# A change to a kernel

A Trainium2 kernel in raw Bass. Each change is traced through the code before it is run; then its result is given, and at the end why.

## The inputs

From the reference program:

~~~python
kernel_name = 'mk_adaln_d1_jaxref_r8_e18a4b'
~~~

The reference program's inputs, by name, type and shape:

~~~text
L0_attn_x: float32 [2, 1024, 256]
L0_attn_Wq: float32 [256, 256]
L0_attn_Wk: float32 [256, 256]
L0_attn_Wv: float32 [256, 256]
L0_attn_Wg1: float32 [256, 16]
L0_attn_Wg2: float32 [16, 256]
L0_attn_bg2: float32 [256]
L0_attn_Wgate: float32 [256, 256]
L0_attn_norm_w: float32 [16]
L0_attn_Wo: float32 [256, 256]
L0_ffn_gate_w: float32 [8, 256]
L0_ffn_expert_fc1: float32 [8, 176, 256]
L0_ffn_expert_fc2: float32 [8, 176, 256]
L0_ffn_expert_proj: float32 [8, 256, 176]
L0_ffn_shared_fc1: float32 [704, 256]
L0_ffn_shared_fc2: float32 [704, 256]
L0_ffn_shared_proj: float32 [256, 704]
L0_ffn_shared_gate_w: float32 [1, 256]
L0_c: float32 [2, 256]
L0_wmod: float32 [256, 1536]
~~~

## The kernel

This version passes the check below. Parts that the changes do not touch are left out, as marked.

~~~python
from contextlib import ExitStack
import concourse.bass as bass
from concourse import mybir
F32 = mybir.dt.float32
U32 = mybir.dt.uint32
I32 = mybir.dt.int32
ALU = mybir.AluOpType
ACT = mybir.ActivationFunctionType
AX_X = mybir.AxisListType.X
P = 128
BATCH, SEQ, HID = 2, 1024, 256
HEADS, HEAD = 16, 16
CHUNK = 64
# ... lines 14 to 16 left out
NE, TOPK, FE, FS = 8, 2, 176, 704
TOK = BATCH * SEQ
KC = HID // P
NTILE = TOK // P
BLK = 512
NBLK = TOK // BLK
BPB = SEQ // BLK
TPB = BLK // P
CPB = BLK // CHUNK
NPAIR = P // 32
FTS = (FS + P - 1) // P
ETILES = 39
ESLOTS = 40
EGRP = 8
# ... lines 31 to 36 stand in the diff
NOWHERE = 1 << 20
X_TOK, X_W0, X_BATCH, X_TURN, X_DW, X_NONE, X_EXP = range(HID, HX)
NROUT = NE + 1
SCALE = HEAD ** -0.5
SH_F = [(f * P, min(P, FS - f * P)) for f in range(FTS)]
BANKS = {("G", 0): 0, ("G", 1): 1, ("V", 0): 0, ("HT", 0): 1, ("HT", 1): 0, ("K", 0): 1, ("RT", 0): 0, ("K", 1): 2,
         ("Q", 0): 3, ("Q", 1): 1, ("V", 1): 0, ("KT", 0): 2, ("KT", 1): 3, ("XT", 0): 1, ("XT", 1): 0, ("WO", 0): 2,
         ("LR", 0): 3, ("WO", 1): 1, ("Z", 0): 2, ("Z", 1): 3}
def unit_order():
# ... lines 46 to 51 left out
    def part(kind, blk, i):
        turn(*([("SD", blk, i)] if kind == "D" else [("SA", blk, i)] + [("SB", blk, i)][:i < FTS - 1]))
    def fill(s, place):
        for kind, blk, i in FILL.get((s, place), ()):
            part(kind, blk, i)
# ... lines 57 to 96 left out
    for f in range(EARLY_UP, FTS):
        part("U", NBLK - 1, f)
# ... lines 99 to 114 left out
def free_dims(ap, dims):
    return bass.AP(ap.tensor, ap.offset, [list(ap.ap[0])] + [list(d) for d in dims])
def adaln_moe(nc, x, cT, wmod, wq, wk, wv, wg1, wg2, bg2, wgate, norm_w, wo,
              router, e_up, e_down, s_up, s_down, out):
    with ExitStack() as ctx:
        def sb(name, shape, dt=F32):
            return ctx.enter_context(nc.sbuf_tensor(name, shape, dt))
# ... lines 122 to 126 left out
        ys_dram = nc.dram_tensor("ys_tokens", (TOPK * TOK, HID), F32, kind="Internal").ap()
        work = [ps("work0", [P, 512]), ps("work1", [P, 512])]
        at_ps = [ps(f"at_ps{j}", [P, 512]) for j in range(NPAIR)]
        o_ps = [ps("o_even", [P, 512]), ps("o_odd", [P, 512])]
        x_sb = sb("x_sb", [P, NTILE, HID])
        xn = sb("xn", [P, TPB, HID])
        xn2 = sb("xn2", [P, TPB, HID])
        h2tok = sb("h2tok", [P, NTILE, HX])
        h2T = sb("h2T", [P, 2, KC, BLK])
        hT = sb("hT", [P, KC, BLK])
        tT = sb("tT", [P, BLK])
        lr_bias = sb("lr_bias", [P, 1])
# ... lines 139 to 147 stand in the diff
        def part(n):
            taken[0] += n
            assert taken[0] <= 12288
            return arena[:, taken[0] - n:taken[0]]
        qeo = part(KC * BLK * 2).rearrange("p (g c h l) -> p g c h l", g=KC, c=CPB, h=2)
        kh = part(KC * BLK).rearrange("p (g n) -> p g n", g=KC)
        qf = part(KC * BLK).rearrange("p (g n) -> p g n", g=KC)
        vpad = part(TPB * KC * NPAIR * 64).rearrange("p (t r w) -> p t r w", t=TPB, r=KC * NPAIR)
        tst = part(KC * CPB * 32).rearrange("p (g c n) -> p g c n", g=KC, c=CPB)
        atm = part(2 * NPAIR * 512).rearrange("p (a j n) -> p a j n", a=2, j=NPAIR)
        wmod_sb = hs[:, :, :].rearrange("p f n -> p (f n)").rearrange("p (k n) -> p k n", k=KC)
        atm_zero = atm[:, 0, :, :].rearrange("p j n -> p (j n)")[:, 0:4 * HX].rearrange("p (t c) -> p t c", c=HX)
        yin = arena[:, 0:NBLK * TOPK * TPB * HID].rearrange("p (q k t c) -> p q k t c", q=NBLK, k=TOPK, t=TPB)
# ... lines 161 to 171 stand in the diff
        f_all = sb("f_all", [P, KC, CPB])
        decay = sb("decay", [P, KC, 32, CPB])
        kv_in = sb("kv_in", [P, KC, 32, CPB])
        state = sb("state", [P, 2, KC, 32, CPB])
        carry = sb("carry", [P, KC, 32])
        tmask = sb("tmask", [P, KC, CPB, 32])
        sq = sb("sq", [P, 2, 512])
        yT = sb("yT", [P, KC, BLK])
        sg = sb("sg", [P, 2, KC, BLK])
        tmp = sb("tmp", [P, 2, HID])
        rows = sb("rows", [P, BATCH, 4, HID])
# ... lines 183 to 191 left out
        tot, incl, base = (yflat[:, i:i + P].rearrange("p (e t) -> p e t", e=NE) for i in (640, 768, 896))
        tge = sg[:, 1, 0, 0:ESLOTS * NE].rearrange("p (i e) -> p i e", e=NE)
        pprod = sg[:, 1, 1, 0:P].rearrange("p (t e) -> p t e", t=NTILE)
        wq_sb, wk_sb, wv_sb, wgate_sb, wo_sb = (sb(n, [P, KC, HID]) for n in
                                                ("wq_sb", "wk_sb", "wv_sb", "wgate_sb", "wo_sb"))
        wg1_sb = sb("wg1_sb", [P, KC, 32])
        wg2_sb = sb("wg2_sb", [P, HID])
# ... lines 199 to 202 left out
        sdn_sb = sb("sdn_sb", [P, FTS, HID])
        ident = sb("ident", [P, P])
# ... lines 205 to 209 left out
        causal = sb("causal", [P, 2 * NPAIR, CHUNK])
# ... lines 211 to 228 left out
        resets = sb("resets", [P, BLK])
        rowreset = sb("rowreset", [P, NE, NTILE])
        cnt_i = sb("cnt_i", [P, NE], I32)
        ntl_i = sb("ntl_i", [P, NE], I32)
        ntl = sb("ntl", [P, NE])
        tend = sb("tend", [P, NE])
        tstart = sb("tstart", [P, NE])
# ... lines 236 to 245 left out
        row_step, row_gain = sq[:, 0, 0:HID], sq[:, 1, :].rearrange("p (a n) -> p a n", a=2)
        yout = er_pos[:, :, :].rearrange("p a (t c) -> p a t c", t=2)
        ld_x = [sem(f"ld_x{i}") for i in range(NBLK)]
        ld_c, ld_mod, ld_wg, ld_wgate, ld_wv, ld_wk, ld_wq, ld_wo, ld_rout, ld_sh, ld_ex = (
            sem(n) for n in ("ld_c", "ld_mod", "ld_wg", "ld_wgate", "ld_wv", "ld_wk", "ld_wq",
                             "ld_wo", "ld_rout", "ld_sh", "ld_ex"))
# ... lines 252 to 277 left out
        xs_ready, ld_xt, xt_full, xT_ready, up_full, esilu_done, h_ready = (
            sem("xs_ready"), [sem(f"ld_xt{i}") for i in range(XPAIRS)], sem("xt_full"), sem("xT_ready"),
            sem("up_full"), sem("esilu_done"), sem("h_ready"))
        hTp_full, hTe_ready, down_full, y_out, ys_stored = (
            sem("hTp_full"), sem("hTe_ready"), sem("down_full"), sem("y_out"), [sem(f"ys_st{i}") for i in range(4)])
# ... lines 283 to 305 left out
        def bank(key):
            return (work + at_ps[2:])[BANK_OF[key]]
# ... lines 308 to 312 left out
            def did(self, ins):
                self.n += 1
                ins.then_inc(self.s, 1)
                return self.n
# ... lines 317 to 320 left out
        def _(sp):
            sp.dma_start(x_sb[:, 0:TPB, :], x[0:BLK, :].rearrange("(t p) c -> p t c", p=P)).then_inc(ld_x[0], 16)
            sp.dma_start(csb[:, :, :], cT).then_inc(ld_c, 16)
            sp.dma_start(wmod_sb[:, :, 0:2 * HID], wmod.rearrange("(k p) n -> p k n", p=P)[:, :, 0:2 * HID]
                         ).then_inc(ld_mod, 16)
            sp.dma_start(wmod_sb[:, :, 2 * HID:6 * HID], wmod.rearrange("(k p) n -> p k n", p=P)[:, :, 2 * HID:6 * HID]
                         ).then_inc(ld_modr, 16)
            sp.wait_ge(zero_ready, 3)
            sp.dma_start(wg1_sb[:, :, 0:LOWR], wg1.rearrange("(k p) n -> p k n", p=P)).then_inc(ld_wg, 16)
            for j in range(NPAIR):
                sp.dma_start(wg2_sb[32 * j:32 * j + LOWR, :], wg2).then_inc(ld_wg, 16)
            for j in range(0, NPAIR, 2):
                sp.dma_start(wg2_sb[32 * j + LOWR:32 * j + LOWR + 1, :], bg2.rearrange("(a n) -> a n", a=1)
                             ).then_inc(ld_wg, 16)
            for w_sb, w, s in ((wgate_sb, wgate, ld_wgate), (wv_sb, wv, ld_wv), (wk_sb, wk, ld_wk),
                               (wq_sb, wq, ld_wq)):
                sp.dma_start(w_sb[:, :, :], w.rearrange("(k p) n -> p k n", p=P)).then_inc(s, 16)
            for i in range(1, NBLK):
                sp.dma_start(x_sb[:, i * TPB:(i + 1) * TPB, :],
                             x[i * BLK:(i + 1) * BLK, :].rearrange("(t p) c -> p t c", p=P)).then_inc(ld_x[i], 16)
            sp.dma_start(wo_sb[:, :, :], wo.rearrange("(k p) n -> p k n", p=P)).then_inc(ld_wo, 16)
            for h in range(P // HEAD):
                sp.dma_start(nw_sb[h * HEAD:(h + 1) * HEAD, :],
                             norm_w.rearrange("(p a) -> p a", a=1)).then_inc(ld_wo, 16)
            sp.dma_start(rout_sb[:, :, :], router.rearrange("(k p) n -> p k n", p=P)).then_inc(ld_rout, 16)
            for k in range(KC):
                up_rows = s_up[k * P:(k + 1) * P, :].rearrange("p (a f) -> p a f", a=2)
                sp.dma_start(sup_sb[:, k, :, :], up_rows[:, :, 0:(FTS - 1) * P]).then_inc(ld_sh, 16)
                sp.dma_start(sup_tail[:, k, :].rearrange("p (a f) -> p a f", a=2),
                             up_rows[:, :, (FTS - 1) * P:FS]).then_inc(ld_sh, 16)
            sp.dma_start(sdn_sb[:, 0:FTS - 1, :],
                         s_down[0:(FTS - 1) * P, :].rearrange("(f p) n -> p f n", p=P)).then_inc(ld_sh, 16)
            sp.dma_start(sdn_sb[0:FS - (FTS - 1) * P, FTS - 1, :], s_down[(FTS - 1) * P:FS, :]).then_inc(ld_sh, 16)
            sp.wait_ge(zero_ready, 5)
            for i in range(ESLOTS // 4):
                sp.dma_start(xs_dram[i * BLK:(i + 1) * BLK, :].rearrange("(t p) c -> p t c", p=P),
                             atm_zero).then_inc(xs_zero, 16)
            sp.wait_ge(set_used, 2 * NBLK)
            for e in range(NE):
# ... lines 360 to 365 stand in the diff
                             xs_dram[bass.ds(q * (2 * P), 2 * P), :].rearrange("(t p) c -> p t c", p=P)
                             ).then_inc(ld_xt[slot], 16)
            for q in range(XPAIRS):
                load_pair(q, q)
            with sp.Fori(0, ESLOTS // EGRP - 1) as grp:
                for u in range(XPAIRS):
                    sp.wait_ge(xt_full, grp * EGRP + 2 * u + 2)
                    sp.wait_ge(goal_ready, grp * EGRP + 2 * u + 2)
                    load_pair(grp * XPAIRS + u + XPAIRS, u)
            for j, s in enumerate(ys_stored):
                sp.wait_ge(s, 16 * len(range(j, ETILES, 4)))
            for q in range(NBLK):
                for k in range(TOPK):
                    r0 = k * TOK + q * BLK
                    sp.dma_start(yin[:, q, k, :, :], ys_dram[r0:r0 + BLK, :].rearrange("(t p) c -> p t c", p=P)
                                 ).then_inc(ld_y[q], 16)
            for t in range(NTILE):
                sp.wait_ge(comb_done, t + 1)
                sp.dma_start(out[t * P:(t + 1) * P, :], x_sb[:, t, :]).then_inc(out_stored[t % TPB], 16)
            for s in out_stored:
                sp.wait_ge(s, 16 * (NTILE // TPB))
        @block.gpsimd
        def _(pool):
# ... lines 389 to 392 left out
            steps.did(g.memset(lr_bias[:, :], 0.0))
            g.memset(eps_c[:, :], EPS).then_inc(zero_ready, 1)
            steps.did(g.memset(ident[:, :], 0.0))
            steps.sync()
            g.affine_select(out=ident[:, :], in_=ident[:, :], compare_op=ALU.not_equal, fill=1.0,
                            base=0, pattern=[[-1, P]], channel_multiplier=1).then_inc(ident_ready, 1)
# ... lines 399 to 404 stand in the diff
                                      base=0, pattern=[[1, P]], channel_multiplier=-1))
            bd_v = bd16[:, :].rearrange("p (h v) -> p h v", v=HEAD)
            steps.did(g.affine_select(out=bd_v, in_=bd_v, compare_op=ALU.is_ge, fill=0.0,
                                      base=0, pattern=[[-HEAD, P // HEAD], [0, HEAD]], channel_multiplier=1))
            steps.sync()
            steps.did(g.affine_select(out=bd_v, in_=bd_v, compare_op=ALU.is_ge, fill=0.0,
                                      base=HEAD - 1, pattern=[[HEAD, P // HEAD], [0, HEAD]], channel_multiplier=-1))
            for e in range(2):
                half = causal[CHUNK * e:CHUNK * (e + 1), :, :]
                steps.sync()
                steps.did(g.affine_select(out=half, in_=half, compare_op=ALU.is_ge, fill=0.0,
                                          base=0, pattern=[[0, 2 * NPAIR], [1, CHUNK]], channel_multiplier=-1))
# ... lines 417 to 422 left out
            steps.did(g.memset(resets[:, :].rearrange("p (c l) -> p c l", l=CHUNK)[:, :, 0:1], 0.0))
# ... lines 424 to 432 left out
            for j in range(NPAIR):
                q = slice(32 * j, 32 * j + 32)
                steps.did(g.tensor_scalar(pmask[q, :], bd16[q, 32 * j:32 * j + 32], float(HEAD), None, ALU.mult))
                steps.sync()
            g.tensor_scalar(qsel[:, :], pmask[:, :].rearrange("p (h v) -> p h v", v=HEAD)[:, :, 0], SCALE, None,
                            ALU.mult).then_inc(const_pool, 1)
# ... lines 439 to 444 left out
            for s in range(NBLK + 1):
                if s >= 1:
                    b = s - 1
                    for e in range(2):
# ... lines 449 to 452 left out
                        g.tensor_tensor(m, m, tokens_of_chunks(sg[:, b % 2, :, :], e), ALU.mult).then_inc(m_ready, 1)
                if s < NBLK:
# ... lines 455 to 461 left out
                    k = steps.did(g.tensor_tensor(f_all[:, :, :], f_base[:, :, :], f_last[:, :, :], ALU.mult))
# ... lines 463 to 466 left out
                    steps.did(g.tensor_tensor(
                        tmask[:, :, :, :], f_base[:, :, :].unsqueeze(3).broadcast_to([P, KC, CPB, 32]),
                        free_dims(pmask[:, :], [[0, KC], [0, CPB], [1, 32]]), ALU.mult))
# ... lines 470 to 472 left out
                    ins = g.tensor_tensor(
                        tst[:, :, 1:CPB, :], state[:, s % 2, :, :, 0:CPB - 1].rearrange("p g v c -> p g c v"),
                        tmask[:, :, 1:CPB, :], ALU.mult)
                    if not first:
                        steps.did(ins)
                        steps.sync()
                        ins = g.tensor_tensor(tst[:, :, 0, :], state[:, 1 - s % 2, :, :, CPB - 1],
                                              tmask[:, :, 0, :], ALU.mult)
# ... lines 481 to 485 left out
            for k in range(TOPK):
                for t in range(NTILE):
                    g.indirect_dma_start(out=xs_dram, out_offset=bass.IndirectOffsetOnAxis(ap=pos_u[:, k, t:t + 1], axis=0),
                                         in_=h2tok[:, t, :], in_offset=None).then_inc(xs_ready, 16)
            pool.wait_ge(texp1_ready, 1)
            def goals(q):
# ... lines 492 to 499 left out
                steps.did(g.tensor_tensor(turned[:, slot, :, :], xt[:, slot, :, X_TURN:X_NONE + 1],
                                          second[:, slot, :].unsqueeze(2).broadcast_to([P, 2, 3]), ALU.mult))
# ... lines 502 to 507 left out
            def put_rows(q):
                for u in range(min(2, ETILES - 2 * q)):
                    i = 2 * q + u
                    pool.wait_ge(y_out, i + 1)
                    g.indirect_dma_start(out=ys_dram, out_offset=bass.IndirectOffsetOnAxis(ap=goal_u[:, i:i + 1], axis=0),
                                         in_=yout[:, q % 2, u, :], in_offset=None, bounds_check=TOPK * TOK - 1,
                                         oob_is_err=False).then_inc(ys_stored[i % 4], 16)
            goals(0)
            goals(1)
            for q in range(EPAIRS):
# ... lines 518 to 523 stand in the diff
                wait_unit(act, ("SD", blk - 1, 1))
            wait_unit(act, ("SA", blk, f))
            a.activation(hs[0:m, f, :], bank(("SA", blk, f))[0:m, :], ACT.Silu).then_inc(silu_done, 1)
        @block.scalar
        def _(act):
            a = nc.scalar
            steps = Steps(act, act_step)
            act.wait_ge(ld_c, 16)
            a.activation(csil[:, :, :], csb[:, :, :], ACT.Silu).then_inc(csil_ready, 1)
# ... lines 533 to 544 left out
            def evac_mod_rows(b, h):
                act.wait_ge(modr_full, 2 * b + h + 1)
                a.activation(rows[:, b, 2 * h:2 * h + 2, :].rearrange("p a n -> p (a n)"),
                             (o_ps if b else at_ps)[h][:, :], ACT.Copy).then_inc(modr_ready, 1)
# ... lines 549 to 556 left out
            def sgate_exp(b):
                act.wait_ge(logit_ready, b + 1)
                a.activation(sgate_e[:, b * TPB:(b + 1) * TPB], logits[:, b * TPB:(b + 1) * TPB, NE], ACT.Exp,
                             scale=-1.0).then_inc(sge_ready, 1)
            def evac_v(s, jj):
                wait_unit(act, ("V", s, jj))
                for t in range(2):
                    ins = a.activation(free_dims(vpad[:, 2 * jj + t, 0, 0:1], [[64, KC * NPAIR], [48, 2], [1, HEAD]]),
                                       bank(("V", s, jj))[:, t * HID:(t + 1) * HID]
# ... lines 566 to 594 left out
            def gate_exps(s):
                for gr in range(KC):
# ... lines 597 to 599 left out
                    a.activation(er_neg[:, gr, :], gk[:, gr, :], ACT.Exp, scale=-1.0 / GATE_NORM).then_inc(neg_ready, 1)
                for gr in range(KC):
                    a.activation(er_pos[:, gr, :], gk[:, gr, :], ACT.Exp, scale=1.0 / GATE_NORM).then_inc(pos_ready, 1)
# ... lines 603 to 606 left out
                a.activation(f_last[:, :, :], gk[:, :, :].rearrange("p g (c l) -> p g c l", c=CPB)[:, :, :, CHUNK - 1],
                             ACT.Exp, scale=1.0 / GATE_NORM).then_inc(fac_ready, 1)
            def out_squares(b):
                act.wait_ge(set_used, 2 * b + 2)
                for e in range(2):
                    if b >= 1:
                        act.wait_ge(y_ready, 2 * b)
                    a.activation(sq[:, e, :], o_ps[e][:, :], ACT.Square).then_inc(sq_ready, 1)
            def out_rms(b):
                for e in range(2):
                    act.wait_ge(ms_full, 2 * b + e + 1)
                    a.activation(sq[:, e, :], at_ps[e][:, :], ACT.Ln, bias=eps_c[:, 0:1]).then_inc(mln_done, 1)
# ... lines 619 to 627 left out
            for s in range(NBLK + 1):
# ... lines 629 to 634 left out
                if s < NBLK:
                    if s >= 2:
                        act.wait_ge(m_ready, 2 * (s - 1))
                    for gr in range(KC):
                        wait_unit(act, ("G", s, gr))
                        a.activation(sg[:, s % 2, gr, :], bank(("G", s, gr))[:, :], ACT.Silu).then_inc(sg_ready, 1)
# ... lines 641 to 699 left out
            silu_tables()
            fill(NBLK, "top2")
            fill(NBLK, "scatter")
            def evac_rows(i, u):
                act.wait_ge(xt_full, i + 1)
# ... lines 705 to 713 stand in the diff
            def odd_rows(q, w, e):
# ... lines 715 to 721 stand in the diff
                e = [act.snap(r, min_val=0, max_val=NE - 1) for r in ereg]
                for u in range(tiles):
                    expert_silu(i0 + u, u)
                    if u % 2:
                        if first and u < 4:
# ... lines 727 to 729 left out
                    if not (last and u + 2 >= tiles):
# ... lines 731 to 734 left out
            group(ESLOTS - EGRP, ESLOTS // 2 - XPAIRS, tiles=ETILES - ESLOTS + EGRP, last=True)
            for f in range(EARLY_UP, FTS):
                silu_up(act, a, NBLK - 1, f)
        def routing_a(dve, v, steps):
# ... lines 739 to 742 left out
            for k in range(TOPK):
                steps.did(v.tensor_tensor(onehot[:, k, :, :], iota_f[:, 0:NE].unsqueeze(1).broadcast_to([P, NTILE, NE]),
                                          topf[:, k, :].unsqueeze(2).broadcast_to([P, NTILE, NE]), ALU.is_equal))
            steps.sync()
            v.tensor_tensor(picked[:, :, :], onehot[:, 0, :, :], onehot[:, 1, :, :], ALU.add).then_inc(picked_ready, 1)
            v.tensor_tensor(dlog[:, :, :], logits[:, :, 0:NE], top8[:, :, 0:1].broadcast_to([P, NTILE, NE]),
# ... lines 749 to 757 left out
            steps.did(v.tensor_tensor(pw[:, :, :], pw[:, :, :], prec[:, :].unsqueeze(2).broadcast_to([P, NTILE, TOPK]), ALU.mult))
# ... lines 759 to 762 left out
        def routing_b(dve, v, steps):
            dve.wait_ge(rank_full, 1)
            te = at_ps[2][:, P:2 * P].rearrange("p (t e) -> p e t", t=NTILE)
            v.tensor_copy(tot[:, :, :], te).then_inc(rank_read, 1)
            dve.wait_ge(rank_read, 1)
            steps.did(v.tensor_tensor_scan(incl[:, :, :].rearrange("p e t -> p (e t)"),
                                           rowreset[:, :, :].rearrange("p e t -> p (e t)"),
                                           tot[:, :, :].rearrange("p e t -> p (e t)"), 0.0, ALU.mult, ALU.add))
# ... lines 771 to 778 left out
            steps.did(v.tensor_tensor_scan(tend[:, :], ones[:, 0:NE], ntl[:, :], 0.0, ALU.mult, ALU.add))
            steps.sync()
            steps.did(v.tensor_tensor(tstart[:, :], tend[:, :], ntl[:, :], ALU.subtract))
            steps.did(v.tensor_tensor(tge[:, :, :], iota_f[:, :].unsqueeze(2).broadcast_to([P, ESLOTS, NE]),
                                      tend[:, :].unsqueeze(1).broadcast_to([P, ESLOTS, NE]), ALU.is_ge))
            steps.sync()
            steps.did(v.tensor_reduce(texp[:, :], tge[:, :, :], AX_X, ALU.add))
            steps.did(v.tensor_scalar(tstart[:, :], tstart[:, :], float(P), None, ALU.mult))
            steps.sync()
            v.tensor_scalar(texp_u[:, :], texp[:, :], float(NE - 1), None, ALU.min).then_inc(texp_ready, 1)
            v.tensor_scalar(texp1[:, :], texp[:, :], 1.0, None, ALU.add).then_inc(texp1_ready, 1)
            steps.did(v.tensor_tensor(base[:, :, :], base[:, :, :], tstart[:, :].unsqueeze(2).broadcast_to([P, NE, NTILE]), ALU.add))
            steps.sync()
            v.tensor_tensor(posf[:, :, :], at_ps[2][:, 0:P].rearrange("p (t e) -> p t e", t=NTILE),
                            base[:, :, :].rearrange("p e t -> p t e"), ALU.add).then_inc(rank_read, 1)
            dve.wait_ge(rank_read, 2)
            for k in range(TOPK):
                steps.did(v.tensor_tensor(pprod[:, :, :], onehot[:, k, :, :], posf[:, :, :], ALU.mult))
# ... lines 797 to 801 left out
        def _(dve):
# ... lines 803 to 812 left out
            def ln_rows(which, n, dst, tile0, last_sem):
                dve.wait_ge(ln_rstd[which], n)
                steps.did(v.scalar_tensor_tensor(out=nmr[:, which, :], in0=mv[:, which, :, 0], scalar=-1.0,
                                                 in1=rstd[:, which, :], op0=ALU.mult, op1=ALU.mult))
                steps.sync()
                for t in range(TPB):
                    ins = v.tensor_scalar(dst[:, t, :], x_sb[:, tile0 + t, :], rstd[:, which, t:t + 1],
                                          nmr[:, which, t:t + 1], ALU.mult, ALU.add)
# ... lines 821 to 834 left out
            def finish_mod_rows(b):
                dve.wait_ge(modr_ready, 2 * b + 2)
                for w in (GA, GB):
                    gv = rows[:, b, w, :]
                    steps.did(v.tensor_scalar(sgn, gv, 0.0, 2.0, ALU.is_ge, ALU.mult))
                    steps.did(v.tensor_scalar(mag, gv, -1.0, None, ALU.mult))
# ... lines 841 to 845 left out
                    steps.did(v.scalar_tensor_tensor(out=gv, in0=sgn, scalar=-1.0, in1=mag, op0=ALU.add, op1=ALU.mult))
# ... lines 847 to 849 left out
            def scale_wo():
                dve.wait_ge(ld_wo, 16 * 9)
                for k in range(KC):
                    steps.did(v.tensor_scalar(wo_sb[:, k, :], wo_sb[:, k, :], nw_sb[:, 0:1], None, ALU.mult))
                steps.sync()
                v.engine_nop().then_inc(rows_ready, 1)
            def mult_up(blk, f):
# ... lines 857 to 863 left out
                v.tensor_tensor(hs[0:m, f, :], linear, hs[0:m, f, :], ALU.mult).then_inc(hs_ready, 1)
# ... lines 865 to 905 left out
            def z_min(s):
# ... lines 907 to 909 left out
                for gr in range(KC):
                    wait_unit(dve, ("Z", s, gr))
                    dve.wait_ge(zabs_done, 2 * s + gr + 1)
                    v.tensor_scalar(gk[:, gr, :], bank(("Z", s, gr))[:, :], 0.0, None, ALU.min).then_inc(zmin_done, 1)
            def log_gate(s, gr):
                dve.wait_ge(zln_done, s + 1)
                dve.wait_ge(zmin_done, 2 * s + gr + 1)
                steps.did(v.tensor_tensor(gk[:, gr, :], gk[:, gr, :], za[:, gr, :], ALU.subtract))
                steps.sync()
                starts = gk[:, gr, :].rearrange("p (c l) -> p c l", c=CPB)[:, :, 0]
# ... lines 920 to 923 left out
                v.tensor_tensor_scan(gk[:, gr, :], resets[:, :], gk[:, gr, :], 0.0,
                                     ALU.mult, ALU.add).then_inc(r_ready, 1)
            def mask_scores(n):
                if n >= 2:
                    dve.wait_ge(set_used, n - 1)
                for j in range(NPAIR):
                    dve.wait_ge(at_full, NPAIR * n + j + 1)
                    v.copy_predicated(atm[:, n % 2, j, :], causal[:, :, :].bitcast(U32).rearrange("p r l -> p (r l)"),
                                      at_ps[j][:, :]).then_inc(atm_ready, 1)
            def h2_rows(b):
                ln_rows(1, b + 1, xn2, b * TPB, None)
                steps.sync()
                ht = h2tok[:, b * TPB:(b + 1) * TPB, 0:HID]
                bc = [rows[:, b // BPB, w, :].unsqueeze(1).broadcast_to([P, TPB, HID]) for w in (CB1, SB_)]
                steps.did(v.tensor_tensor(xn2[:, :, :], xn2[:, :, :], bc[0], ALU.mult))
                steps.sync()
                v.tensor_tensor(ht, xn2[:, :, :], bc[1], ALU.add).then_inc(h2tok_ready, 1)
            def gated_out(b):
                for e in range(2):
                    dve.wait_ge(m_ready, 2 * b + e + 1)
                    ov = o_ps[e][:, :].rearrange("p (g t l) -> p g t l", g=KC, t=TPB)
                    yv = yT[:, :, :].rearrange("p g (t h l) -> p g t h l", t=TPB, h=2)[:, :, :, e, :]
                    v.tensor_tensor(yv, ov, sq[:, e, :].rearrange("p (g t l) -> p g t l", g=KC, t=TPB),
                                    ALU.mult).then_inc(y_ready, 1)
            def add_out(b, jj):
                wait_unit(dve, ("WO", b, jj))
                steps.sync()
                ga2 = rows[:, b // BPB, GA, :].unsqueeze(1).broadcast_to([P, 2, HID])
                v.tensor_tensor(tmp[:, :, :], bank(("WO", b, jj))[:, :].rearrange("p (t c) -> p t c", t=2), ga2,
                                ALU.mult).then_inc(woev_done, 1)
# ... lines 954 to 957 left out
            def next_state(s):
# ... lines 959 to 962 left out
                for e in range(2):
                    dve.wait_ge(kv_full, 2 * s + e + 1)
                    fl = f_last[:, :, :].rearrange("p g (t h) -> p g t h", h=2)[:, :, :, e]
                    v.tensor_tensor(kv_v[:, :, :, e, :], at_ps[e][:, 0:256].rearrange("p (g t v) -> p g t v", g=KC, t=TPB),
                                    fl.unsqueeze(3).broadcast_to([P, KC, TPB, 32]), ALU.mult).then_inc(kvin_ready, 1)
                dve.wait_ge(kvin_ready, 2 * s + 2)
                dve.wait_ge(decay_ready, 2 * s + 2)
                if s % BPB:
                    steps.did(v.tensor_tensor(carry[:, :, :], state[:, 1 - s % 2, :, :, CPB - 1],
                                              f_all[:, :, 0:1].broadcast_to([P, KC, 32]), ALU.mult))
# ... lines 973 to 977 left out
                v.tensor_tensor_scan(state[:, s % 2, :, :, :].rearrange("p g v c -> p (g v c)"),
                                     decay[:, :, :, :].rearrange("p g v c -> p (g v c)"),
                                     kv_in[:, :, :, :].rearrange("p g v c -> p (g v c)"), 0.0,
                                     ALU.mult, ALU.add).then_inc(state_ready, 1)
            dve.wait_ge(const_pool, 1)
            z_min(0)
            for s in range(NBLK + 1):
# ... lines 985 to 1009 left out
                if s < NBLK:
                    for gr in range(KC):
                        wait_unit(dve, ("K", s, gr))
                        dve.wait_ge(neg_ready, 2 * s + gr + 1)
                        v.tensor_tensor(kh[:, gr, :], bank(("K", s, gr))[:, :], er_neg[:, gr, :], ALU.mult).then_inc(kh_ready, 1)
# ... lines 1015 to 1020 left out
                if s + 1 < NBLK:
                    dve.wait_ge(ln_rstd[0], s + 2)
                    v.scalar_tensor_tensor(out=nmr[:, 0, :], in0=mv[:, 0, :, 0], scalar=-1.0, in1=rstd[:, 0, :],
                                           op0=ALU.mult, op1=ALU.mult).then_inc(nmr_ready, 1)
                if s < NBLK:
                    for gr in range(KC):
                        wait_unit(dve, ("Q", s, gr))
                        dve.wait_ge(pos_ready, 2 * s + gr + 1)
                        for h_ in range(2):
                            v.scalar_tensor_tensor(
                                out=qeo[:, gr, :, h_, :], in0=bank(("Q", s, gr))[:, :].rearrange("p (c l) -> p c l", c=CPB),
                                scalar=qsel[:, h_:h_ + 1], in1=er_pos[:, gr, :].rearrange("p (c l) -> p c l", c=CPB),
                                op0=ALU.mult, op1=ALU.mult).then_inc(qeo_ready, 1)
# ... lines 1034 to 1051 left out
            evac_logits(NBLK - 1)
            top_two(NBLK - 1)
            sgate_of(NBLK - 1)
            routing_a(dve, v, steps)
            routing_b(dve, v, steps)
            fill(NBLK, "top2")
# ... lines 1058 to 1068 stand in the diff
                dve.wait_ge(goal_ready, i + 2)
                for t in range(2):
                    v.scalar_tensor_tensor(out=row_gain[:, t, :], in0=row_step, scalar=goal[:, (u // 2) % XPAIRS, t, 2:3],
                                           in1=rows[:, 0, GB, :], op0=ALU.mult, op1=ALU.add).then_inc(gain_ready, 1)
            def evac_y(i0, q0, u):
                dve.wait_ge(down_full, q0 + u // 2 + 1)
                dve.wait_ge(gain_ready, i0 + u + 2 - u % 2)
                v.scalar_tensor_tensor(out=yout[:, (u // 2) % 2, u % 2, :], in0=work[u % 2][:, 0:HID],
                                       scalar=goal[:, (u // 2) % XPAIRS, u % 2, 1:2], in1=row_gain[:, u % 2, :],
                                       op0=ALU.mult, op1=ALU.mult).then_inc(y_out, 1)
# ... lines 1079 to 1082 left out
            def group(i0, q0, tiles=EGRP, first=False):
                for u in range(0, tiles, 2):
# ... lines 1085 to 1088 left out
                    if u + 1 < tiles:
# ... lines 1090 to 1103 left out
            group(ESLOTS - EGRP, ESLOTS // 2 - XPAIRS, tiles=ETILES - ESLOTS + EGRP)
# ... lines 1105 to 1129 left out
        def shared_up(pe, t_, begin, blk, f):
            if blk == 0 and f == 0:
                pe.wait_ge(ld_sh, 16 * (2 * KC + 2))
            f0, m = SH_F[f]
            if f == FTS - 1:
                o = begin(("SA", blk, f))
                for k in range(KC):
                    ins = t_.matmul(o[:, :], sup_tail[:, k, :], h2T_of[blk][:, k, :],
# ... lines 1138 to 1140 left out
            for kind, w in (("SA", 0), ("SB", 1)):
                o = begin((kind, blk, f))
                for k in range(KC):
                    ins = t_.matmul(o[0:m, :], sup_sb[:, k, w, f0:f0 + m], h2T_of[blk][:, k, :],
                                    start=(k == 0), stop=(k == KC - 1))
                ins.then_inc(unit_full, 1)
        def shared_down(pe, t_, begin, blk, jj):
            pe.wait_ge(hs_ready, FTS * (blk + 1))
            o = begin(("SD", blk, jj))
            for t in range(2):
                tk = slice((2 * jj + t) * P, (2 * jj + t + 1) * P)
                for f, (_, m) in enumerate(SH_F):
                    ins = t_.matmul(o[:, t * HID:(t + 1) * HID], hs[0:m, f, tk], sdn_sb[0:m, f, :],
# ... lines 1154 to 1156 left out
        def _(pe):
            t_ = nc.tensor
# ... lines 1159 to 1163 left out
            def project(key, w, gr, rhs, between=lambda: None):
                o = begin(key)
                for k in range(KC):
                    ins = t_.matmul(o[:, :], w[:, k, gr * P:(gr + 1) * P], rhs[:, k, :],
# ... lines 1168 to 1174 left out
            for w in range(2):
                for h in range(KC):
                    for k in range(KC):
                        c0 = w * HID + h * P
                        ins = t_.matmul(o[:, (w * KC + h) * BATCH:(w * KC + h + 1) * BATCH], wmod_sb[:, k, c0:c0 + P],
# ... lines 1180 to 1182 left out
            def mod_rows(b, h):
                pe.wait_ge(ld_modr, 16)
                o = (o_ps if b else at_ps)[h]
                for k in range(KC):
                    ins = t_.matmul(o[:, :], csil_b[:, k, b, :], wmod_sb[:, k, (h + 1) * 512:(h + 2) * 512],
# ... lines 1188 to 1190 left out
            def score(n, q, j):
                tl, gr = q // KC, q % KC
                r = slice(32 * j, 32 * j + 32)
                for e in range(2):
                    c = 4 * (n % 2) + 2 * tl + e
                    ins = t_.matmul(at_ps[j][CHUNK * e:CHUNK * (e + 1), q * P:(q + 1) * P],
                                    kh[r, gr, c * CHUNK:(c + 1) * CHUNK],
# ... lines 1198 to 1294 left out
            def mean_squares(b):
                for e in range(2):
                    pe.wait_ge(sq_ready, 2 * b + e + 1)
                    t_.matmul(at_ps[e][:, :], bd16[:, :], sq[:, e, :], start=True, stop=True).then_inc(ms_full, 1)
# ... lines 1299 to 1305 left out
            def project_out(b, jj):
# ... lines 1307 to 1310 left out
                for t in range(2):
                    tk = slice((2 * jj + t) * P, (2 * jj + t + 1) * P)
                    for k in range(KC):
                        ins = t_.matmul(o[:, t * HID:(t + 1) * HID], yT[:, k, tk], wo_sb[:, k, :],
                                        start=(k == 0), stop=(k == KC - 1))
                ins.then_inc(unit_full, 1)
            def key_values(s, e):
# ... lines 1318 to 1324 left out
                ks = slice(CHUNK * e, CHUNK * (e + 1))
                for gr in range(KC):
                    for t in range(TPB):
                        reg = slice((gr * TPB + t) * 32, (gr * TPB + t + 1) * 32)
                        for j in range(NPAIR):
                            r = slice(32 * j, 32 * j + 32)
                            ins = t_.matmul(at_ps[e][r, reg], ktok[ks, t, gr, r],
# ... lines 1332 to 1424 left out
            t_.matmul(at_ps[2][:, 0:P], tri[:, :], pv, start=True, stop=True)
            t_.matmul(at_ps[2][:, P:2 * P], ones[:, :], pv, start=True, stop=True).then_inc(rank_full, 1)
            fill(NBLK, "scatter")
            def rows_T(i, u):
# ... lines 1429 to 1431 left out
                for k in range(KC):
                    ins = t_.transpose(at_ps[u % 2][:, k * P:(k + 1) * P], xt[:, u // 2, u % 2, k * P:(k + 1) * P],
                                       ident[:, :])
# ... lines 1435 to 1440 left out
            def up(i, u, e):
                pe.wait_ge(xT_ready, i + 1)
                at_least(pe, h_ready, i, -1)
                for k in range(KC):
                    ins = t_.matmul(at_ps[2 + u % 2][:, 0:2 * FE], xT[:, u % 2, k * P:(k + 1) * P],
                                    eup[:, bass.ds(e, 1), k, :].rearrange("p a n -> p (a n)"), start=(k == 0), stop=(k == KC - 1))
                ins.then_inc(up_full, 1)
# ... lines 1448 to 1472 stand in the diff
            def fetch_experts(i0):
                pe.load(ereg, texp_u[0:1, bass.ds(i0, EGRP)])
            eprev = [pe.alloc_register(f"expert_prev{u}") for u in range(2)]
            def group(i0, q0, before=None, tiles=EGRP, last=False):
                e = [pe.snap(r, min_val=0, max_val=NE - 1) for r in ereg]
# ... lines 1478 to 1482 left out
                for u in range(0, tiles, 2):
                    up(i0 + u, u, e[u])
                    if not (last and u + 2 >= tiles):
                        rows_T(i0 + u + 2, (u + 2) % EGRP)
                    pair_behind(lambda i, q, w, _: hid_T(i, q, w), u)
                    if u + 1 < tiles:
                        up(i0 + u + 1, u + 1, e[u + 1])
                        if not (last and u + 3 >= tiles):
                            rows_T(i0 + u + 3, (u + 3) % EGRP)
                    pair_behind(down, u)
                    if u == 0:
                        for r, v_ in zip(eprev, e[-2:]):
                            pe.reg_mov(r, v_)
                        if not last:
                            fetch_experts(i0 + EGRP)
# ... lines 1498 to 1504 stand in the diff
            fetch_experts(0)
            rows_T(0, 0)
            rows_T(1, 1)
            group(0, 0)
            with pe.Fori(1, ESLOTS // EGRP - 1) as grp:
                group(grp * EGRP, grp * XPAIRS, before=previous())
            group(ESLOTS - EGRP, ESLOTS // 2 - XPAIRS, before=previous(), tiles=ETILES - ESLOTS + EGRP, last=True)
            hid_T(ETILES - 1, EPAIRS - 1, XPAIRS - 1, tiles=1)
            down(ETILES - 1, EPAIRS - 1, XPAIRS - 1, previous()[0:1], tiles=1)
            pe.wait_ge(y_out, ETILES)
            for f in range(EARLY_UP, FTS):
                shared_up(pe, t_, begin, NBLK - 1, f)
            for jj in range(2):
                shared_down(pe, t_, begin, NBLK - 1, jj)
def kernel(**inputs):
# ... lines 1520 to 1523 left out
    arrays = {
        "x": v["L0_attn_x"].reshape(TOK, HID),
        "cT": v["L0_c"].reshape(BATCH, KC, P).transpose(2, 1, 0),
        "wmod": np.concatenate([v["L0_wmod"][:, i * HID:(i + 1) * HID] for i in (0, 1, 2, 3, 4, 5)], axis=1),
# ... lines 1528 to 1532 left out
        "e_down": v["L0_ffn_expert_proj"].transpose(0, 2, 1),
# ... lines 1534 to 1542 left out
    out = nc.dram_tensor("out_rows", (TOK, HID), F32, kind="ExternalOutput").ap()
    adaln_moe(nc, out=out, **args)
    r = run_bass_kernel_spmd(nc, [data], core_ids=[0])
    return r.results[0]["out_rows"].reshape(BATCH, SEQ, HID)
~~~

## The check

Each version is built for the chip and then run in the instruction-level simulator with its race detector on. The run must end, and the outputs must be finite and agree with the reference within bounds. A version can fail by a data race, a semaphore race, a deadlock, NaN or inf, wrong values, a read of memory that it has not written, or a refusal by the build. The simulator fills memory that was never written with NaN and refuses most reads of bytes that still belong to an earlier tile. The race detector takes semaphore waits and drains, with what follows from them, as order. Queue order serves between TensorE's matmuls and transposes, except in the row-tile case below; on another engine it does not order a compute instruction's write after an earlier compute instruction's read, whatever the distance. It also counts as data races, when nothing orders them, two engines on one PSUM bank and 32-partition quadrant, reads included; two matmuls from different row tiles of one tiling mode into one bank and quadrant; and two Pool instructions in which different Q7 cores both read or both write the same 16 partitions, the cores being counted from each operand's start partition. A wait on an engine's compute instruction covers its earlier compute instructions. Most reads of SBUF or PSUM bytes last written under another tensor's name are refused, padding included.

## Change 1, to the kernel above

~~~diff
--- before.py
+++ after.py
@@ -31,6 +31,8 @@
 EPAIRS = (ETILES + 1) // 2
 FE0 = P
 FE1 = FE - FE0
+ODD0 = P + CHUNK
+EPW = ODD0 + FE
 XPAIRS = EGRP // 2
 XS_ROWS = ESLOTS * P
 HX = HID + 7
@@ -139,9 +141,10 @@
         za = sb("za", [P, KC, BLK])
         h2T_of = [h2T[:, 0, :, :], h2T[:, 1, :, :], za[:, :, :], hT[:, :, :]]
         ktok = xn2[:, :, :].rearrange("p t (g c) -> p t g c", g=KC)
-        gk = sb("gk", [P, KC, BLK])
+        gate_pair = sb("gate_pair", [P, 2, KC, BLK])
+        gk, er_neg = gate_pair[:, 0, :, :], gate_pair[:, 1, :, :]
+        edn_odd = gate_pair[:, :, :, :].rearrange("p a k (e n) -> p (a k e) n", n=HID)
         er_pos = sb("er_pos", [P, KC, BLK])
-        er_neg = sb("er_neg", [P, KC, BLK])
         hs = sb("hs", [P, FTS, BLK])
         arena = sb("arena", [P, 12288])
         taken = [0]
@@ -161,11 +164,11 @@
         taken[0] = 0
         eup = part(NE * KC * 2 * FE).rearrange("p (e k n) -> p e k n", e=NE, k=KC)
         edn = part(2 * NE * HID).rearrange("p (k e n) -> p k e n", e=NE, k=2)
-        edn_odd = xn2[:, 0:2, :]
+        tail_odd = xn2[:, 0:2, :]
         xt = h2tok[:, 0:EGRP, :].rearrange("p (a t) c -> p a t c", t=2)
         xT = part(2 * KC * P).rearrange("p (a n) -> p a n", a=2)
-        esil = part(4 * FE).rearrange("p (a n) -> p a n", a=4)
-        hTe = part(2 * 4 * P).rearrange("p (a n) -> p a n", a=2)
+        hTe = part(2 * 3 * P).rearrange("p (a n) -> p a n", a=2)
+        esil = part(2 * EPW).rearrange("p (a n) -> p a n", a=2)
         gbase = sb("gbase", [P, KC, CPB])
         f_base = sb("f_base", [P, KC, CPB])
         f_last = sb("f_last", [P, KC, CPB])
@@ -360,6 +363,7 @@
                 sp.dma_start(eup[:, e, :, :], e_up[e].rearrange("(k p) n -> p k n", p=P)).then_inc(ld_ex, 16)
             sp.dma_start(edn[:, 0, :, :], e_down[:, 0:FE0, :].rearrange("e p n -> p e n")).then_inc(ld_ex, 16)
             sp.dma_start(edn[0:FE1, 1, :, :], e_down[:, FE0:FE, :].rearrange("e p n -> p e n")).then_inc(ld_ex, 16)
+            sp.dma_start(edn_odd, e_down[:, FE1:FE, :].rearrange("e p n -> p e n")).then_inc(ld_ex, 16)
             sp.wait_ge(xs_ready, 16 * TOPK * NTILE)
             def load_pair(q, slot):
                 sp.dma_start(xt[:, slot, :, :],
@@ -399,6 +403,7 @@
             for m in (ones, tri, bd16, causal):
                 steps.did(g.memset(m[:, :] if m is not causal else m[:, :, :], 1.0 if m is not bd16 else 1.0 / HEAD))
             steps.did(g.memset(rowreset[:, :, :], 1.0))
+            steps.did(g.memset(esil[:, :, FE:ODD0], 0.0))
             steps.did(g.memset(resets[:, :], 1.0))
             steps.sync()
             steps.did(g.affine_select(out=tri[:, :], in_=tri[:, :], compare_op=ALU.is_gt, fill=0.0,
@@ -518,6 +523,8 @@
                 if q + 2 < EPAIRS:
                     goals(q + 2)
                 put_rows(q)
+        def hidden(u):
+            return esil[:, (u // 2) % 2, (u % 2) * ODD0:(u % 2) * ODD0 + FE]
         def silu_up(act, a, blk, f):
             m = SH_F[f][1]
             if blk >= 1 and f == 0:
@@ -705,9 +712,9 @@
                 a.activation(xT[:, u % 2, :], at_ps[u % 2][:, 0:KC * P], ACT.Copy).then_inc(xT_ready, 1)
             def expert_silu(i, u):
                 act.wait_ge(up_full, i + 1)
-                a.activation(esil[:, u % 4, :], at_ps[2 + u % 2][:, 0:FE], ACT.Silu).then_inc(esilu_done, 1)
+                a.activation(hidden(u), at_ps[2 + u % 2][:, 0:FE], ACT.Silu).then_inc(esilu_done, 1)
             act.wait_ge(texp_ready, 1)
-            act.wait_ge(ld_ex, 16 * (NE + 2))
+            act.wait_ge(ld_ex, 16 * (NE + 3))
             ereg = [act.alloc_register(f"odd_expert{u}") for u in range(EGRP)]
             evac_rows(0, 0)
             evac_rows(1, 1)
@@ -715,7 +722,7 @@
                 act.wait_ge(down_full, q - 1)
                 copy_odd_rows(w, e)
             def copy_odd_rows(w, e):
-                a.activation(edn_odd[CHUNK:CHUNK + FE1, w % 2, :], edn[0:FE1, 1, bass.ds(e, 1), :].rearrange("p a n -> p (a n)"),
+                a.activation(tail_odd[CHUNK:CHUNK + FE1, w % 2, :], edn[0:FE1, 0, bass.ds(e, 1), :].rearrange("p a n -> p (a n)"),
                              ACT.Copy).then_inc(odd_ready, 1)
             def group(i0, q0, tiles=EGRP, first=False, last=False):
                 act.load(ereg, texp_u[0:1, bass.ds(i0, EGRP)])
@@ -1058,11 +1065,10 @@
             fill(NBLK, "scatter")
             def expert_h(i, u):
                 dve.wait_ge(esilu_done, i + 1)
-                v.tensor_tensor(esil[:, u % 4, :], at_ps[2 + u % 2][:, FE:2 * FE], esil[:, u % 4, :],
-                                ALU.mult).then_inc(h_ready, 1)
+                v.tensor_tensor(hidden(u), at_ps[2 + u % 2][:, FE:2 * FE], hidden(u), ALU.mult).then_inc(h_ready, 1)
             def evac_hT(q, w):
                 dve.wait_ge(hTp_full, q + 1)
-                v.tensor_copy(hTe[:, w % 2, :], o_ps[w % 2][:, 0:4 * P]).then_inc(hTe_ready, 1)
+                v.tensor_copy(hTe[:, w % 2, :], o_ps[w % 2][:, 0:3 * P]).then_inc(hTe_ready, 1)
             def row_gains(i, u):
                 if not isinstance(i, int) or i:
                     dve.wait_ge(y_out, i)
@@ -1448,25 +1454,25 @@
             def hid_T(i, q, w, tiles=2):
                 pe.wait_ge(h_ready, i + tiles)
                 at_least(pe, hTe_ready, q, -1)
-                o = o_ps[w % 2]
+                o, hid = o_ps[w % 2], esil[:, w % 2, :]
                 for t in range(tiles):
-                    ins = t_.transpose(o[:, t * P:(t + 1) * P], esil[:, (2 * w + t) % 4, 0:FE0], ident[:, :])
-                for t in range(tiles):
-                    m = CHUNK * t + FE1
-                    ins = t_.transpose(o[0:m, (2 + t) * P:(3 + t) * P], esil[:, (2 * w + t) % 4, FE - m:FE], ident[:, :])
-                ins.then_inc(hTp_full, 1)
+                    f0 = t * (ODD0 + FE1)
+                    t_.transpose(o[:, t * P:(t + 1) * P], hid[:, f0:f0 + P], ident[:, :])
+                m = FE1 if tiles == 1 else CHUNK + FE1
+                t_.transpose(o[0:m, 2 * P:3 * P], hid[:, P:P + m], ident[:, :]).then_inc(hTp_full, 1)
             def down(i, q, w, e, tiles=2):
                 pe.wait_ge(hTe_ready, q + 1)
                 at_least(pe, y_out, i, 0)
                 for t in range(tiles):
+                    main = edn_odd if t else edn[:, 0, :, :]
                     t_.matmul(work[t][:, 0:HID], hTe[:, w % 2, t * P:(t + 1) * P],
-                              edn[:, 0, bass.ds(e[t], 1), :].rearrange("p a n -> p (a n)"), start=True, stop=False)
+                              main[:, bass.ds(e[t], 1), :].rearrange("p a n -> p (a n)"), start=True, stop=False)
                 ins = t_.matmul(work[0][:, 0:HID], hTe[0:FE1, w % 2, 2 * P:3 * P],
                                 edn[0:FE1, 1, bass.ds(e[0], 1), :].rearrange("p a n -> p (a n)"), start=False, stop=True)
                 if tiles == 2:
                     pe.wait_ge(odd_ready, q + 1)
                     r = slice(CHUNK, CHUNK + FE1)
-                    ins = t_.matmul(work[1][:, 0:HID], hTe[r, w % 2, 3 * P:4 * P], edn_odd[r, w % 2, :],
+                    ins = t_.matmul(work[1][:, 0:HID], hTe[r, w % 2, 2 * P:3 * P], tail_odd[r, w % 2, :],
                                     start=False, stop=True)
                 ins.then_inc(down_full, 1)
             ereg = [pe.alloc_register(f"expert{u}") for u in range(EGRP)]
@@ -1498,7 +1504,7 @@
             def previous():
                 return [pe.snap(r, min_val=0, max_val=NE - 1) for r in eprev]
             pe.wait_ge(texp_ready, 1)
-            pe.wait_ge(ld_ex, 16 * (NE + 2))
+            pe.wait_ge(ld_ex, 16 * (NE + 3))
             pe.wait_ge(shev_done, 2 * NBLK - 2)
             pe.wait_ge(mln_done, 2 * NBLK)
             pe.wait_ge(rank_read, 2)
~~~

### Trace

1. Hunks, in order.
 - Constants: `ODD0 = P + CHUNK` = 192, `EPW = ODD0 + FE` = 368.
 - `gk` and `er_neg` become halves of one tensor `gate_pair`; `edn_odd` becomes an eight-expert view of it.
 - `tail_odd` takes over `xn2[:, 0:2, :]`; in the arena, `hTe` shrinks to 2x384 and moves ahead of `esil`, now 2x368.
 - SP: one more DMA into `edn_odd`, on `ld_ex`.
 - Pool: a memset of `esil[:, :, FE:ODD0]`.
 - New helper `hidden(u)`.
 - ACT: `expert_silu` writes `hidden(u)`; the wait goes to `16 * (NE + 3)`; `copy_odd_rows` reads `edn[0:FE1, 0, ...]`.
 - DVE: `expert_h` uses `hidden(u)`; `evac_hT` copies 384 columns.
 - PE: `hid_T` does three transposes, `down` takes odd main weights from `edn_odd`, and the `ld_ex` wait is raised.

2. Arena sums, in fp32 columns. `eup` 8·2·352 = 5632, `edn` 2·8·256 = 4096 (to 9728), `xT` 512 (to 10240), `hTe` 768 (to 11008), `esil` 736 (to 11744). The assert allows 12288. `gate_pair` is 2·2·512 = 2048 columns, exactly the two tensors it replaces, so SBUF does not grow.

3. Does the early memset survive? The first-phase arena parts are `qeo` 2048, `kh` 1024, `qf` 1024, `vpad` 4·8·64 = 2048, `tst` 512, `atm` 4096: they end at 10752. `esil` starts at 11008, past all of them. The gaps lie at 11184..11200 and 11552..11568. `yin` covers 0..8192. No printed write reaches the gaps after the memset. In the old order `esil` would have begun at 10240, under `atm`; the swap is what makes the early memset last.

4. Who orders the memset before PE reads it? It is `steps.did(...)`, followed by `steps.sync()`, and Pool later posts `const_pool`. DVE does `dve.wait_ge(const_pool, 1)` long before it posts `h_ready`, and `hid_T` waits `h_ready`. The chain is closed. Its Pool neighbours write other tensors, and all span partitions from 0.

5. `hTe` now overlaps `atm` columns 10240..10752, that is part of `atm[:, 1]`. Can a late PE read of `atm` meet `evac_hT`? DVE waits `hTp_full`, posted by a PE transpose issued after all attention work, and a wait on it covers earlier PE instructions. `atm`'s printed writer is also DVE, with PE's wait on `atm_ready` between. `atm_zero` spans 6656..7708, outside `hTe`. This closes.

6. `hidden(u)` by hand. u=0: slot 0, columns 0..176. u=1: slot 0, 192..368. u=2 and 3: slot 1. u=4: slot 0 again. u=7: slot 1, 192..368. The width is 176 every time, the end is 368 = `EPW`, and the gap 176..192 is never rewritten. `hid_T` takes `esil[:, w % 2, :]`; with u = 2w+t, (u//2)%2 = w%2, so writer and reader agree, across groups too since EGRP holds four pairs.

7. Transposes for a full pair. t=0: f0=0, even features 0..128. t=1: f0 = 192+48 = 240, columns 240..368, odd features 48..176. Third: m = 112, columns 128..240: rows 0..48 are even features 128..176, rows 48..64 the zero gap, rows 64..112 odd features 0..48. Shapes are in [128, m] and out [m, 128], with m at most 128. Output columns 0..384 sit in one 2 KiB bank.

8. Are the weights matched? Even main: `edn[:, 0, e0]`, features 0..128; tail `hTe[0:48, ..., 256:384]` with `edn[0:48, 1, e0]`, features 128..176. Odd main: `hTe[:, 128:256]` with `edn_odd`, loaded from `e_down[:, FE1:FE, :]`, features 48..176. Odd tail: rows 64..112 with `tail_odd[64:112]`, copied from `edn[0:48, 0, e]`, features 0..48. Each covers 176 features once. Both tail operands start at partition 64, a legal row position, and the two tails write different banks (`work[0]`, `work[1]`).

9. The last pair has tiles=1: the last group has 39-40+8 = 7 tiles, u=6, w=3, slot 1, offset 0. Then m=48, columns 128..176, and `down` runs only t=0 and the even tail. `evac_hT` still copies columns 128..256, stale but finite from earlier pairs, and nobody reads that copy.

10. Rows 112..128 of columns 256..384 in `o_ps` are copied without a transpose writing them. Were they ever written? `mod_rows` with b=1 writes `o[:, :]` of both `o_ps`, and attention uses the same tensors, so the data is initialised under that name. As the Trainium skill's PSUM page says, a first matmul clears bits, not data, and ScalarE/VectorE reads still see the old data. `down` never reads those rows.

11. Write-after-read on `esil`: tile 4's silu writes slot 0 while pair 0's transposes may read both halves. `hid_T` of pair 0 is issued in the u=2 trip between `up(2)` and `up(3)`; ACT waits `up_full` ≥ 5 for tile 4, from a later PE matmul, which covers them. The read side waits `h_ready` ≥ i+2, so both halves are complete before the joint transpose. For `hTe`, `hid_T(q)` is issued after `down(q-1)`, hence after `down(q-2)`; `evac_hT(q)` waits on it. Both close.

12. `edn_odd` shape: "p a k (e n) -> p (a k e) n" with n=256 gives 2·2·2 = 8 = NE, with strides 1024, 512, 256 that merge. The DMA source is 128 x 8 x 256, equal to the destination. `ds(e, 1)` on it has the form used on `edn`.

13. Is `gate_pair` idle when that DMA lands? SP has passed `set_used` ≥ 8, the last attention set. `er_neg`'s printed reader makes `kh`, which `score` consumes before a set can be used. ACT's `f_last` read of `gk` feeds DVE's `kv_in`, then `state`, then Pool's `tst`. The `tst` matmuls, the `fac_ready` wait in `next_state` and the place of the `set_used` increment are left out, so the end of that chain is not printed. No printed line touches `gk` or `er_neg` after the loop; `yout` is on `er_pos`, which stays separate. Left-out view definitions could borrow them, but nothing printed shows it.

14. `ld_ex` counts: 8 `eup`, 2 `edn`, 1 new = 11 = NE+3, so 176. Both printed waits ask 176, PE's before any `down` and ACT's before any odd copy. Increments and waits agree, and the full sum leaves no partial meeting.

15. Operands: ACT and DVE write SBUF at `hidden(u)`, starting at partition 0; `expert_h` has one PSUM input; the Pool memset is in SBUF. All are legal.

16. Weighing: layout, features, slots, counts and orders agree. The riskiest new access is the DMA over `gate_pair`, guarded by `sp.wait_ge(set_used, 2 * NBLK)`; only unprinted uses of `gk` or `er_neg` could break it, as a data race. The forecast is a pass.

Verdict before the run: it passes the check (chance of passing: 84 in 100).

### Result

The version passed the check. It also gave the right result on a Trainium2 chip.

## Why change 1 passed

A near version produced NaN or inf:

~~~text
NonfiniteError: o_odd has 2048 nan elements, 4.166666666666666%
~~~

From that version to this one:

~~~diff
--- before.py
+++ after.py
@@ -168,6 +168,6 @@
         xt = h2tok[:, 0:EGRP, :].rearrange("p (a t) c -> p a t c", t=2)
         xT = part(2 * KC * P).rearrange("p (a n) -> p a n", a=2)
+        hTe = part(2 * 3 * P).rearrange("p (a n) -> p a n", a=2)
         esil = part(2 * EPW).rearrange("p (a n) -> p a n", a=2)
-        hTe = part(2 * 3 * P).rearrange("p (a n) -> p a n", a=2)
         gbase = sb("gbase", [P, KC, CPB])
         f_base = sb("f_base", [P, KC, CPB])
@@ -404,4 +404,5 @@
                 steps.did(g.memset(m[:, :] if m is not causal else m[:, :, :], 1.0 if m is not bd16 else 1.0 / HEAD))
             steps.did(g.memset(rowreset[:, :, :], 1.0))
+            steps.did(g.memset(esil[:, :, FE:ODD0], 0.0))
             steps.did(g.memset(resets[:, :], 1.0))
             steps.sync()
~~~

The joint third transpose in `hid_T` reads `hid[:, P:P + m]` with m = 112, columns 128 to 240 of a slot. `hidden(u)` fills 0 to 176 and 192 to 368, so columns 176 to 192 get no data from any tile. They become rows 48 to 64 of the third output block.

The line that keeps this right is `steps.did(g.memset(esil[:, :, FE:ODD0], 0.0))`. With `hTe` placed first, the gaps lie at arena columns 11184..11200 and 11552..11568, past `atm`'s end at 10752, so the attention phase does not overwrite the zeros.

The near version lacked the memset and had `esil` at 10240. Slot 0's gap, 10416..10432, fell inside `atm`, which likely left finite data. Slot 1's gap, 10784..10800, lay past `atm`, in bytes no printed line writes. Slot 1 goes to `o_ps[1]`, the `o_odd` of the message. The count fits: 16 rows by 128 columns is 2048, and 2048 of 128·384 = 49152 is 4.1667%.

The deciding rule, NaN in memory never written, comes from the check. `down` reads only `hTe[0:FE1, ...]` and rows 64 to 112 of that block, so those NaN rows would likely not reach an output on a chip; for the near version that is not run.

The trace in hindsight. Steps 3, 4 and 7 decided it: the gap columns are read, the memset fills them, their place past 10752 keeps them, and `const_pool` and `h_ready` order them before PE. Step 16 calls the DMA over `gate_pair` the riskiest access, while the near run failed on the gap. Step 13 rested on left-out lines for the last uses of `gk` and `er_neg`; the pass shows no race there in the simulator. Step 5 relied on an unprinted `atm_ready` wait, and step 11 on the unprinted body of `pair_behind`.

To carry over. When two tiles are packed into one row so that a single transpose spans both, list the padding columns it reads, and check that they are initialised and lie where no earlier view of the arena overwrites them.
